# A change to a kernel

A Trainium2 kernel in Tile. Each change is traced through the code before it is run; then its result is given, and at the end why.

## The inputs

From the reference program:

~~~python
kernel_name = 'mk_adaln_d2_jaxref_r8_508d01'
~~~

The reference program's inputs, by name, type and shape:

~~~text
L0_attn_x: float32 [32, 256, 128]
L0_attn_Wq: float32 [128, 128]
L0_attn_bq: float32 [128]
L0_attn_Wk: float32 [128, 128]
L0_attn_bk: float32 [128]
L0_attn_Wv: float32 [128, 128]
L0_attn_bv: float32 [128]
L0_attn_Wo: float32 [128, 128]
L0_attn_bo: float32 [128]
L0_attn_slopes: float32 [16]
L0_ffn_router_weight: float32 [128, 16]
L0_ffn_gate_up_proj: float32 [16, 128, 128]
L0_ffn_gate_up_proj_bias: float32 [16, 128]
L0_ffn_down_proj: float32 [16, 64, 128]
L0_ffn_down_proj_bias: float32 [16, 128]
L0_c: float32 [32, 128]
L0_wmod: float32 [128, 768]
L1_attn_W_query: float32 [16, 128, 8]
L1_attn_W_key: float32 [16, 128, 8]
L1_attn_W_val: float32 [16, 128, 8]
L1_attn_W_out: float32 [16, 8, 128]
L1_ffn_router_w: float32 [16, 128]
L1_ffn_Wg: float32 [16, 128, 64]
L1_ffn_Wu: float32 [16, 128, 64]
L1_ffn_Wd: float32 [16, 64, 128]
L1_ffn_Sg: float32 [128, 256]
L1_ffn_Su: float32 [128, 256]
L1_ffn_Sd: float32 [256, 128]
L1_ffn_shared_gate_w: float32 [128, 1]
L1_c: float32 [32, 128]
L1_wmod: float32 [128, 768]
~~~

## The kernel

This version passes the check below. Parts that the changes do not touch are left out, as marked.

~~~python
import math
from contextlib import ExitStack
import concourse.bass as bass
import concourse.tile as tile
from concourse import mybir
from concourse.masks import make_identity
from concourse._compat import with_exitstack
F32 = mybir.dt.float32
U32 = mybir.dt.uint32
I32 = mybir.dt.int32
AF = mybir.ActivationFunctionType
ALU = mybir.AluOpType
AX = mybir.AxisListType
PSUM = bass.MemoryType.PSUM
B, S, D = 32, 256, 128
H, HD = 16, 8
E, FI, FS = 16, 64, 256
EPS = 1e-5
P = 128
CB = 2
CT = CB * S
NT = CT // P
NCHUNK = B // CB
NQ = S // P
G, J, R = 2, 8, 16
ST, A, W = 4, 2, 32
R_ROW, R_COL = HD, HD + 1
# ... lines 28 to 34 stand in the diff
        self.first, self.end = GROUPS[k]
        self.l = self.first // NCHUNK
        self.tokens = (self.end - self.first) * CT
        self.stride = self.tokens + P
        self.rows = E * self.stride + P
        self.tiles = 2 * self.tokens // P + E
        self.batches = self.tiles // NT
        self.gathered = self.l == 0
HR = D + 2
H_W, H_ID = D, D + 1
NOWHERE = 4 * B * S
TILES = 2 * 8 * CT // P + E
V_BQ, V_BK, V_SQ, V_SK, V_KONE, V_QONE, V_BO, V_BG, V_BU, V_SG = 0, 2, 4, 6, 8, 9, 10, 11, 19, 27
NVEC = 28
@with_exitstack
def two_layers(
# ... lines 51 to 76 left out
    wd1: bass.AP,
# ... lines 78 to 81 left out
):
    nc = tc.nc
    scale = 1.0 / math.sqrt(HD)
    const = ctx.enter_context(tc.tile_pool(name="const", bufs=1))
    def loaded(name, src, shape, eng=None):
        t = const.tile(shape, F32, tag=name, name=name)
        (eng or nc.sync).dma_start(t, src)
        return t
    xs = []
    def load_x(c):
        t = const.tile([P, NT, D], F32, tag=f"x{c}", name=f"x{c}")
        nc.sync.dma_start(t, x[c * CB : (c + 1) * CB].rearrange("b (t p) f -> p (b t) f", p=P))
        xs.append(t)
    load_x(0)
    vec = loaded("vec", vecs, [P, NVEC], nc.scalar)
    wq = [loaded("wq0", wq0, [P, G * P])]
    wk = [loaded("wk0", wk0, [P, G * P])]
# ... lines 99 to 102 left out
    groups = [Group(k) for k in range(len(GROUPS))]
    for c in range(1, NCHUNK):
        load_x(c)
    wq.append(loaded("wq1", wq1, [P, G * P]))
    wk.append(loaded("wk1", wk1, [P, G * P]))
    wv.append(loaded("wv1", wv1, [P, D]))
    wo.append(loaded("wo1", wo1, [P, D]))
    wr1g = const.tile([P, E + 1], F32, tag="wr1g", name="wr1g")
    nc.sync.dma_start(wr1g[:, :E], wr1)
    wr.append(wr1g)
    sg = loaded("sg1", sg1, [P, FS])
    su = loaded("su1", su1, [P, FS])
    sd = loaded("sd1", sd1, [P, 2, D])
    dram = ctx.enter_context(tc.tile_pool(name="dram", bufs=1, space=bass.MemoryType.DRAM))
    hs = [dram.tile([g.rows, HR], F32, tag=f"hs{g.k}", name=f"hs{g.k}") for g in groups]
    ys = [
# ... lines 119 to 121 left out
        for g in groups
    ]
    rows = [dram.tile([B, 7 * D], F32, tag=f"rows{l}", name=f"rows{l}") for l in range(2)]
    bgt = dram.tile([E, 2, FI], F32, tag="bgt", name="bgt")
    ident = const.tile([P, P], F32, tag="ident", name="ident")
    make_identity(nc, ident)
# ... lines 128 to 130 left out
    pos = passing.enter_context(tc.tile_pool(name="pass", bufs=1)).tile([P, S], F32, tag="pos", name="pos")
    nc.gpsimd.iota(pos, [[1, S]], base=0, channel_multiplier=0, allow_small_or_imprecise_dtypes=True)
    iota_e = const.tile([P, NT, E], F32, tag="iota_e", name="iota_e")
    nc.gpsimd.iota(iota_e, [[0, NT], [1, E]], base=0, channel_multiplier=0, allow_small_or_imprecise_dtypes=True)
    vaug = []
    for i in range(2):
        t = const.tile([P, NT, G * ST, A, W], F32, tag=f"vaug{i}", name=f"vaug{i}")
        nc.gpsimd.memset(t, 0.0)
        for a in range(A):
            nc.gpsimd.memset(t[:, :, :, a, a * R + HD : a * R + HD + 1], 1.0)
        vaug.append(t)
    mpad = []
    for i in range(2):
        t = const.tile([P, G, NQ, J, R], F32, tag=f"mpad{i}", name=f"mpad{i}")
        nc.gpsimd.memset(t, 0.0)
        mpad.append(t)
    bqs = const.tile([P, G], F32, tag="bqs", name="bqs")
    nc.vector.tensor_scalar(
        bqs, vec[:, V_BQ : V_BQ + G], scale, vec[:, V_QONE : V_QONE + 1], ALU.mult, ALU.add
    )
    masks = const.tile([P, A], F32, tag="masks", name="masks")
# ... lines 152 to 155 left out
    nc.vector.tensor_scalar(kones, masks, vec[:, V_KONE : V_KONE + 1], None, ALU.mult)
    chosen = const.tile([P, NCHUNK, NT, 2], F32, tag="chosen", name="chosen")
    rowed = const.tile([P, NCHUNK, 2, NT], F32, tag="rowed", name="rowed")
    kadd = const.tile([P, G, S], F32, tag="kadd", name="kadd")
    for g in range(G):
        nc.vector.tensor_scalar(
            kadd[:, g, :], pos, vec[:, V_SK + g : V_SK + g + 1], vec[:, V_BK + g : V_BK + g + 1], ALU.mult, ALU.add
# ... lines 163 to 165 left out
    part = const.tile([P, 1], F32, tag="part", name="part")
    nc.gpsimd.iota(part, [[0, 1]], base=0, channel_multiplier=1, allow_small_or_imprecise_dtypes=True)
    below = const.tile([P, P], F32, tag="below", name="below")
    nc.vector.tensor_scalar(below, pos[:, :P], part, None, ALU.is_gt)
    ebase = {}
    for s_ in sorted({g.stride for g in groups}):
        ebase[s_] = const.tile([P, NT, E], F32, tag=f"ebase{s_}", name=f"ebase{s_}")
        nc.vector.tensor_scalar(ebase[s_], iota_e, float(s_), None, ALU.mult)
    ids = const.tile([P, TILES // 2, 2], U32, tag="ids", name="ids")
    nc.gpsimd.iota(ids, [[2 * P, TILES // 2], [1, 2]], base=0, channel_multiplier=2)
    empty = const.tile([P, HR], F32, tag="empty", name="empty")
    nc.gpsimd.memset(empty, 0.0)
    nc.gpsimd.iota(empty.bitcast(U32)[:, H_ID:], [[0, 1]], base=NOWHERE, channel_multiplier=0)
    for g in groups:
        nc.sync.dma_start(hs[g.k][E * g.stride :, :], empty)
    tile0 = const.tile([E, TILES], F32, tag="tile0", name="tile0")
    nc.gpsimd.iota(tile0, [[P, TILES]], base=0, channel_multiplier=0, allow_small_or_imprecise_dtypes=True)
    upto = const.tile([E, E], F32, tag="upto", name="upto")
    nc.vector.tensor_scalar(upto, pos[:E, :E], part[:E], None, ALU.is_ge)
    nc.vector.tensor_copy(wr1g[:, E : E + 1], vec[:, V_SG : V_SG + 1])
    aT = const.tile([FI + 1, NT, P], F32, tag="aT", name="aT")
    nc.gpsimd.memset(aT[FI : FI + 1], 2.0)
    passing.close()
    mods, acts, wms = [], [], []
    with tc.tile_pool(name="mod", bufs=2) as mp, tc.tile_pool(name="modp", bufs=2, space=PSUM) as mpp:
        def finished(m, l, shape):
            for k in (1, 4):
                nc.vector.tensor_scalar(m[:, k, :], m[:, k, :], 1.0, None, ALU.add)
            for k in (2, 5):
                sgn = mp.tile(list(shape), F32, tag="sgn", name=f"sgn{l}_{k}")
                nc.vector.tensor_scalar(sgn, m[:, k, :], 0.0, 2.0, ALU.is_ge, ALU.mult)
                neg = mp.tile(list(shape), F32, tag="neg", name=f"neg{l}_{k}")
                nc.vector.tensor_scalar(neg, m[:, k, :], -1.0, 0.25, ALU.mult, ALU.max)
                mag = mp.tile(list(shape), F32, tag="mag", name=f"mag{l}_{k}")
                nc.vector.tensor_tensor(mag, m[:, k, :], neg, ALU.max)
                nc.vector.scalar_tensor_tensor(m[:, k, :], sgn, -1.0, mag, ALU.add, ALU.mult)
        for l in range(2):
# ... lines 203 to 207 left out
            nc.scalar.activation(sig, ct, AF.Tanh, scale=0.5)
            act = mp.tile([P, B], F32, tag="silu", name=f"silu{l}")
            nc.vector.tensor_scalar(sig, sig, 0.5, 0.5, ALU.mult, ALU.add)
            nc.vector.tensor_tensor(act, ct, sig, ALU.mult)
            acts.append(act)
            wms.append(wm)
# ... lines 214 to 221 left out
            mods.append(m)
        wide_ = mp.tile([P, 2, B], F32, tag="wide", name="wide")
        nc.vector.tensor_copy(wide_[:, 0, :], bvc.to_broadcast([P, B]))
        nc.vector.tensor_copy(wide_[:, 1, :], vec[:, V_BO : V_BO + 1].to_broadcast([P, B]))
        bop = mpp.tile([B, D], F32, tag="bop", name="bop")
        nc.tensor.matmul(bop, wide_[:, 0, :], wo[0], start=True, stop=False)
        nc.tensor.matmul(bop, wide_[:, 1, :], ident, start=False, stop=True)
        for l in range(2):
            ps = [mpp.tile([B, 3, D], F32, tag="rps", name=f"rps{l}_{n}") for n in range(2)]
# ... lines 231 to 238 left out
            if l == 0:
                nc.vector.tensor_tensor(r[:, 6, :], r[:, 2, :], bop, ALU.mult)
# ... lines 241 to 244 left out
        nc.tensor.transpose(bt, vec[:, V_BG : V_BG + 2 * NPAIR], ident)
        bts = mp.tile([2 * NPAIR, P], F32, tag="bts", name="bts")
        nc.scalar.copy(bts, bt)
        for n in range(2):
            for a_ in range(2):
                nc.scalar.dma_start(
                    bgt.rearrange("(q a) n i -> a n q i", a=2)[a_, n],
                    bts[n * NPAIR : (n + 1) * NPAIR, a_ * FI : (a_ + 1) * FI],
                )
    scattered = [[] for _ in groups]
    returned = [[] for _ in groups]
    def apart(ins, group, kept):
        tc.declare_no_dep(ins.ins, group=group, reason="rows of their own")
        tc.add_to_no_dep_group(group, ins.ins)
        kept.append(ins.ins)
    def behind(ins, kept):
        for k in kept:
            tc.add_manual_dep(
                ins.ins,
                k.name,
                mybir.DependencyInfo(mybir.DependencyClass.Sync, mybir.DependencyReason.DATA),
                reason="reads rows of any of them",
            )
    def per_seq(t, i):
        return t[:, i * S : (i + 1) * S]
    def of_seq(t):
        return t.rearrange("p (i n) d -> p i n d", i=CB)
    def wide_row(r):
        return r.unsqueeze(2).to_broadcast([P, CB, NT // CB, D])
# ... lines 274 to 280 stand in the diff
    small = ctx.enter_context(tc.tile_pool(name="small", bufs=2))
    expp = ctx.enter_context(tc.tile_pool(name="expp", bufs=4))
    psc = ctx.enter_context(tc.tile_pool(name="psc", bufs=1, space=PSUM))
    ppv = ctx.enter_context(tc.tile_pool(name="ppv", bufs=1, space=PSUM))
    mm = ctx.enter_context(tc.tile_pool(name="pmm", bufs=1, space=PSUM))
    pe_ = ctx.enter_context(tc.tile_pool(name="pex", bufs=1, space=PSUM))
    ctx.enter_context(
        tc.manual_schedule(engines={et.PE, et.Activation, et.DVE, et.Pool, et.SP})
    )
    qas, kas, krs, q2s, exs, pvs, cus, ctxs = {}, {}, {}, {}, {}, {}, {}, {}
    xns, hTs, cxs, ps, routes, sts, zts = {}, {}, {}, {}, {}, {}, {}
    gbs, bcs, wogs, hrows, places, slots, yts, cnts = {}, {}, {}, {}, {}, {}, {}, {}
    def unit(t):
        b, w = divmod(t, 4)
        C, w2 = divmod(b, CB * G)
        return C, w2 // G, w2 % G, w // 2, w % 2
    NU = CHUNKS * CB * G * 4
    AHEAD = 10
    def single(name):
        return mm.tile([P, CT], F32, tag="mm", name=name)
    def stats(C, ab, n):
        l, c = where(C)
        u = f"_{ab}{C}"
        if n == 0:
            st = small.tile([P, NT, 6], F32, tag=f"st{ab}", name=f"st{u}")
            mv = small.tile([P, NT, 2], F32, tag=f"mv{ab}", name=f"mv{u}")
            sts[C, ab] = st, mv
        st, mv = sts[C, ab]
        for t in range(2 * n, 2 * n + 2):
            nc.vector.bn_stats(st[:, t, :], xs[c][:, t, :])
            nc.vector.bn_aggr(mv[:, t, :], st[:, t, :])
        if n == 1:
            ve = small.tile([P, NT], F32, tag=f"ve{ab}", name=f"ve{u}")
            nc.vector.tensor_scalar(ve, mv[:, :, 1], EPS, None, ALU.add)
            sts[C, ab] = ve, mv
    def power(C, ab):
        ve, mv = sts[C, ab]
        rstd = small.tile([P, NT], F32, tag=f"rstd{ab}", name=f"rstd_{ab}{C}")
        nc.gpsimd.tensor_tensor(rstd, ve, mhalf, ALU.pow)
        sts[C, ab] = rstd, mv
    def offset(C, ab):
        rstd, mv = sts[C, ab]
        off = small.tile([P, NT], F32, tag=f"off{ab}", name=f"off_{ab}{C}")
        nc.vector.scalar_tensor_tensor(off, mv[:, :, 0], -1.0, rstd, ALU.mult, ALU.mult)
        sts[C, ab] = off, rstd
    def norm(C, ab, n):
        l, c = where(C)
        u = f"_{ab}{C}"
        if n == 0:
            xns[C, ab] = once.tile([P, NT, D], F32, tag=f"xn{ab}", name=f"xn{u}")
        off, rstd = sts[C, ab]
        for t in range(2 * n, 2 * n + 2):
            nc.scalar.activation(
                xns[C, ab][:, t, :],
                xs[c][:, t, :],
                AF.Identity,
                bias=off[:, t : t + 1],
                scale=rstd[:, t : t + 1],
            )
    def turned(xn, u):
        p = single(f"xnT{u}")
        for t in range(NT):
            nc.tensor.transpose(p[:, t * P : (t + 1) * P], xn(t), ident)
# ... lines 344 to 346 left out
    def mod_a(C):
        l, c = where(C)
        hTs[C] = once.tile([P, CT], F32, tag="hT", name=f"hT_a{C}")
        for i in range(CB):
            b = c * CB + i
            nc.scalar.activation(
                per_seq(hTs[C], i),
# ... lines 354 to 356 left out
                scale=mods[l][:, 1, b : b + 1],
            )
    def fetch_rows(C):
        l, c = where(C)
        bcs[C] = work.tile([P, CB, 3, D], F32, tag="bc", name=f"bc_{C}")
        nc.sync.dma_start(
            bcs[C].rearrange("p i k d -> p i (k d)"),
            rows[l][c * CB : (c + 1) * CB, 2 * D : 5 * D].partition_broadcast(P),
        )
        if l == 0:
            gbs[C] = once.tile([P, CB, D], F32, tag="gb", name=f"gb_{C}")
            nc.sync.dma_start(
                gbs[C], rows[l][c * CB : (c + 1) * CB, 6 * D :].partition_broadcast(P)
            )
    def add_bias(C):
        l, c = where(C)
        if l == 0:
            nc.vector.tensor_tensor(
                of_seq(xs[c]), of_seq(xs[c]), wide_row(gbs[C]), ALU.add
            )
    def gate_wo(C):
        l, c = where(C)
        wogs[C] = once.tile([P, CB, D], F32, tag="wog", name=f"wog_{C}")
        nc.gpsimd.tensor_tensor(
            wogs[C], wo[l].unsqueeze(1).to_broadcast([P, CB, D]), bcs[C][:, :, 0, :], ALU.mult
        )
    def h_rows(C):
        xn = xns[C, "b"]
        nc.gpsimd.tensor_tensor(of_seq(xn), of_seq(xn), wide_row(bcs[C][:, :, 2, :]), ALU.mult)
        hrows[C] = work.tile([P, NT, 2, HR], F32, tag="hrow", name=f"hrow_{C}")
        nc.gpsimd.tensor_tensor(
            hrows[C][:, :, 0, :D].rearrange("p (i n) d -> p i n d", i=CB),
            of_seq(xn),
            wide_row(bcs[C][:, :, 1, :]),
# ... lines 391 to 396 stand in the diff
    def turn_b(C):
        ps["tb", C] = turned(lambda t: hrows[C][:, t, 0, :D], f"_b{C}")
    def keep_h(C):
        hTs[C, "b"] = work.tile([P, CT], F32, tag="hTb", name=f"hT_b{C}")
        nc.scalar.copy(hTs[C, "b"], ps["tb", C])
    def logits(C):
        l, c = where(C)
        lp = mm.tile([P, NT, E + l], F32, tag="mm", name=f"lp_{C}")
        for t in range(NT):
            nc.tensor.matmul(
                lp[:, t, :], hTs[C, "b"][:, t * P : (t + 1) * P], wr[l], start=True, stop=True
# ... lines 408 to 414 stand in the diff
        val = small.tile([P, NT, E], F32, tag="val", name=f"val{u}")
        m8 = small.tile([P, NT, 8], F32, tag="m8", name=f"m8{u}")
        i8 = small.tile([P, NT, 8], U32, tag="i8", name=f"i8{u}")
        ix = chosen[:, c] if l == 0 else small.tile([P, NT, 2], F32, tag="ix", name=f"ix{u}")
        def two(t):
            nc.vector.max(m8[:, t, :], val[:, t, :])
            nc.vector.max_index(i8[:, t, :], m8[:, t, :], val[:, t, :])
        if l == 0:
            nc.vector.tensor_copy(val, lp)
            yield
            two(0)
            yield
            two(1)
            two(2)
            yield
            two(3)
            d = small.tile([P, NT, 2], F32, tag="d", name=f"d{u}")
            nc.vector.tensor_tensor(
                d, m8[:, :, 0:2], m8[:, :, 0:1].to_broadcast([P, NT, 2]), ALU.subtract
            )
            top = small.tile([P, NT, 2], F32, tag="top", name=f"top{u}")
            nc.scalar.activation(top, d, AF.Exp)
        else:
            lg = small.tile([P, NT, E + 1], F32, tag="lg", name=f"lg{u}")
            nc.vector.tensor_copy(lg, lp)
            yield
            mx = small.tile([P, NT, 1], F32, tag="mx", name=f"mx{u}")
            nc.vector.tensor_reduce(mx[:, :, 0], lg[:, :, :E], AX.X, ALU.max)
            df = small.tile([P, NT, E], F32, tag="df", name=f"df{u}")
            nc.vector.tensor_tensor(df, lg[:, :, :E], mx.to_broadcast([P, NT, E]), ALU.subtract)
            ex = small.tile([P, NT, E], F32, tag="exr", name=f"exr{u}")
            nc.scalar.activation(ex, df, AF.Exp)
            zt = small.tile([P, NT, 1], F32, tag="zt", name=f"zt{u}")
            nc.scalar.activation(zt, lg[:, :, E : E + 1], AF.Tanh, scale=0.5)
            yield
            zts[C] = small.tile([P, NT, 1], F32, tag="z", bufs=4, name=f"z{u}")
            nc.vector.tensor_scalar(zts[C], zt, 1.0, 0.25, ALU.add, ALU.mult)
            sm = small.tile([P, NT, 1], F32, tag="sm", name=f"sm{u}")
            nc.vector.tensor_reduce(sm[:, :, 0], ex, AX.X, ALU.add)
            nc.vector.reciprocal(sm, sm)
            nc.vector.tensor_tensor(val, ex, sm.to_broadcast([P, NT, E]), ALU.mult)
            two(0)
            yield
# ... lines 458 to 460 left out
            top = m8
        nc.vector.tensor_copy(ix, i8[:, :, 0:2])
        yield
        rs = small.tile([P, NT, 1], F32, tag="rs", name=f"rs{u}")
        nc.vector.tensor_tensor(rs, top[:, :, 0:1], top[:, :, 1:2], ALU.add)
        nc.vector.reciprocal(rs, rs)
        nc.vector.scalar_tensor_tensor(
            hrows[C][:, :, :, H_W], top[:, :, 0:2], 0.5, rs.to_broadcast([P, NT, 2]), ALU.mult, ALU.mult
        )
        oh = small.tile([P, 2, NT, E], F32, tag="oh", name=f"oh{u}")
        for n in range(2):
            nc.vector.tensor_tensor(
                oh[:, n], iota_e, ix[:, :, n : n + 1].to_broadcast([P, NT, E]), ALU.is_equal
# ... lines 474 to 479 stand in the diff
            nc.gpsimd.memset(cnt[:, 0, :], 0.0)
        else:
            nc.gpsimd.tensor_copy(cnt[:, 0, :], cnts[C - 1][:, NT, :])
        for t in range(NT):
            nc.gpsimd.tensor_tensor(cnt[:, t + 1, :], cnt[:, t, :], both[:, t, :], ALU.add)
        cnts[C] = cnt
# ... lines 486 to 502 stand in the diff
        nc.vector.tensor_reduce(sf, oh, AX.X, ALU.add)
# ... lines 504 to 509 stand in the diff
            out=hs[g.k],
            out_offset=bass.IndirectOffsetOnAxis(ap=slots[C][:, k, t : t + 1], axis=0),
            in_=hrows[C][:, t, k, :],
            in_offset=None,
            bounds_check=g.rows - 1,
# ... lines 515 to 523 stand in the diff
        return gr
    shifts, gslots = {}, {}
    def y_slots(X):
        C = X - NCHUNK
        if C < 0:
            return
        oh = small.tile([P, 2, NT, E], F32, tag="oh2", bufs=1, name=f"oh2_{C}")
        for n in range(2):
            nc.vector.tensor_tensor(
                oh[:, n],
                iota_e,
                chosen[:, C, :, n : n + 1].to_broadcast([P, NT, E]),
                ALU.is_equal,
            )
        nc.vector.tensor_tensor(
            oh,
            oh,
            shifts[group_of(C).k].unsqueeze(1).unsqueeze(1).to_broadcast([P, 2, NT, E]),
            ALU.mult,
        )
        sh = small.tile([P, 2, NT], F32, tag="sh", name=f"sh_{C}")
        nc.vector.tensor_reduce(sh, oh, AX.X, ALU.add)
        gslots[C] = small.tile([P, 2, NT], U32, tag="gslot", name=f"gslot_{C}")
        nc.vector.tensor_tensor(gslots[C], sh, rowed[:, C], ALU.add)
    def y_gather(X, k):
        C = X - NCHUNK
# ... lines 550 to 552 left out
        if k == 0:
            yts[C] = work.tile([P, NT, D], F32, tag="y", name=f"yt{C}"), gate_rows(C)
        for t in range(NT):
            ins = nc.gpsimd.indirect_dma_start(
                out=yts[C][0][:, t, :],
                out_offset=None,
                in_=ys[g.k],
                in_offset=bass.IndirectOffsetOnAxis(ap=gslots[C][:, k, t : t + 1], axis=0),
                compute_op=ALU.add if k else ALU.bypass,
            )
            if k == 0 and t == 0:
                behind(ins, returned[g.k])
            yield
# ... lines 566 to 572 stand in the diff
                ys[g.k][r0 : r0 + 2 * CT, :].rearrange("(t p k) d -> k p t d", p=P, k=2)[k],
            )
            if k == 0:
                behind(ins, returned[g.k])
# ... lines 577 to 583 stand in the diff
        nc.vector.tensor_tensor(of_seq(y), of_seq(y), wide_row(gr), ALU.mult)
        nc.vector.tensor_tensor(xs[c], y, xs[c], ALU.add)
    gathers = {}
    def y_load(X, n):
        if X < NCHUNK:
            return
        if n == 0:
            gathers[X] = [y_gather(X, k) for k in range(2)]
        for _ in range(2):
            next(gathers[X][n // 2])
    def y_add(X):
        if X >= NCHUNK:
            y_added(X - NCHUNK)
    def proj_q(C, g):
        l, c = where(C)
        ps["q", C, g] = single(f"qp_{C}_{g}")
        nc.tensor.matmul(
            ps["q", C, g], wq[l][:, g * P : (g + 1) * P], hTs[C], start=True, stop=True
        )
    def keep_q(C, g):
        l, c = where(C)
        if g == 0:
            qas[C] = work.tile([P, G, CT], F32, tag="qa", name=f"qa_{C}")
        to, of = qas[C][:, g, :], ps["q", C, g]
        if l == 0:
            nc.scalar.activation(to, of, AF.Identity, bias=bqs[:, g : g + 1], scale=scale)
        else:
            nc.scalar.mul(to, of, scale)
    def proj_k(C, g):
        l, c = where(C)
        ps["k", C, g] = single(f"kp_{C}_{g}")
        nc.tensor.matmul(
            ps["k", C, g], wk[l][:, g * P : (g + 1) * P], hTs[C], start=True, stop=True
        )
    def mask_k(C, g, of):
        for a in range(A):
            nc.scalar.activation(
# ... lines 621 to 624 left out
                scale=masks[:, a : a + 1],
            )
    def keep_k(C, g):
        l, c = where(C)
        if g == 0:
            kas[C] = work.tile([P, A, G, CT], F32, tag="ka", name=f"ka_{C}")
        of = ps["k", C, g]
# ... lines 632 to 634 left out
        krs[C, g] = once.tile([P, CT], F32, tag="kr", name=f"kr_{C}_{g}")
        nc.vector.tensor_tensor(
            krs[C, g].rearrange("p (i s) -> p i s", i=CB),
            of.rearrange("p (i s) -> p i s", i=CB),
            kadd[:, g : g + 1, :].to_broadcast([P, CB, S]),
            ALU.add,
        )
    def keep_k2(C, g):
        if where(C)[0] == 0:
            mask_k(C, g, krs[C, g])
    def proj_v(C):
        l, c = where(C)
        vp = mm.tile([P, NT, D], F32, tag="mm", name=f"vp_{C}")
        for t in range(NT):
            nc.tensor.matmul(
                vp[:, t, :], hTs[C][:, t * P : (t + 1) * P], wv[l], start=True, stop=True
            )
        ps["v", C] = vp
    def keep_v(C):
        for a in range(A):
            nc.scalar.copy(
                vaug[C % 2][:, :, :, a, a * R : a * R + HD],
                ps["v", C].rearrange("p t (g a d) -> p t g a d", a=A, d=HD)[:, :, :, a, :],
            )
    def copy_pv(C, i):
        cus[C, i] = once.tile([P, G, S], F32, tag="cu", name=f"cu_{C}_{i}")
        nc.scalar.copy(cus[C, i], pvs[C, i])
    def turn_pv(C, i):
        tp = mm.tile([P, NQ * G * J, R], F32, tag="mm", name=f"tp_{C}_{i}")
        for n in range(NQ):
            for g in range(G):
                m = (n * G + g) * J
                nc.tensor.transpose(
                    tp[:, m : m + J, :].rearrange("p j r -> p (j r)"),
                    cus[C, i][:, g, n * P : (n + 1) * P],
                    ident,
                )
        ps["tp", C, i] = tp
    def divide(C, i):
        tp = ps["tp", C, i]
        rec = small.tile([P, NQ * G * J, 1], F32, tag="rec", name=f"rec_{C}_{i}")
        nc.vector.reciprocal(rec, tp[:, :, HD : HD + 1])
        cx = once.tile([P, NQ * G * J, HD], F32, tag="cx", name=f"cx_{C}_{i}")
        nc.vector.tensor_tensor(cx, tp[:, :, 0:HD], rec.to_broadcast([P, NQ * G * J, HD]), ALU.mult)
        cxs[C, i] = cx
    def turn_ctx(C, i):
        ps["c", C, i] = single(f"cT_{C}_{i}")
        for n in range(NQ):
            nc.tensor.transpose(
                ps["c", C, i][:, n * P : (n + 1) * P],
                cxs[C, i][:, n * G * J : (n + 1) * G * J].rearrange("p g d -> p (g d)"),
                ident,
            )
    def keep_ctx(C, i):
        if i == 0:
            ctxs[C] = once.tile([P, CT], F32, tag="ctxT", name=f"ctxT_{C}")
        nc.scalar.copy(per_seq(ctxs[C], i), ps["c", C, i][:, :S])
    def proj_o(C):
        ps["y", C] = mm.tile([P, NT, D], F32, tag="mm", name=f"y_{C}")
        for t in range(NT):
            nc.tensor.matmul(
                ps["y", C][:, t, :],
                ctxs[C][:, t * P : (t + 1) * P],
                wogs[C][:, t * CB // NT, :],
# ... lines 699 to 714 left out
    def shift_q(C, i):
        q2 = work.tile([P, G, S], F32, tag="q2", name=f"q2_{C}_{i}")
# ... lines 717 to 777 left out
        C = t // 16 + dc
        if 0 <= C < CHUNKS:
            what(C, *rest)
    def pair(kind, name):
        return psc.tile([P, 2, NQ * S], F32, tag=f"sc{kind}", name=name)
    def maxima_parts(t):
        C, i, s, a, half = unit(t)
# ... lines 785 to 797 left out
        def after():
            to = mpad[i][:, s, :, 4 * half + a : 4 * half + a + 3 : 2, R_ROW]
# ... lines 800 to 808 left out
        C, i, s, a, half = unit(t)
# ... lines 810 to 828 left out
    def values(t, n):
        C, i, s, a, _ = unit(t)
        if s == 0 and a == 0 and n == 0:
            pvs[C, i] = ppv.tile([P, G, S], F32, tag="pv", name=f"pv_{C}_{i}")
# ... lines 833 to 841 left out
    def bank(n, name):
        return pe_.tile([P, CT], F32, tag=f"e{n}", name=name)
# ... lines 844 to 851 left out
    weights = {}
# ... lines 853 to 868 left out
        weights[l] = wgu.rearrange("p e n -> p (e n)"), wdd.rearrange("p e d -> p (e d)")
    tables = {}
    def table_jobs(g):
# ... lines 872 to 876 left out
        end = once.tile([E, 1], F32, tag="end", name=f"end{k}")
# ... lines 878 to 914 left out
        def looked_up(p):
# ... lines 916 to 923 left out
            if g.gathered:
                shifts[k] = small.tile([P, E], F32, tag="shift", name=f"shift{k}")
# ... lines 926 to 928 left out
        return [
            (f"count{k}", count, counted),
            (f"add{k}", add_up, added_up),
            (f"look{k}", look_up, looked_up),
        ]
    hl, es, bgs, xTs, gus, acs, yps, yws, pst, mids = {}, {}, {}, {}, {}, {}, {}, {}, {}, {}
    def load(g, b):
        k = g.k
        hl[k, b] = work.tile([P, NT, HR], F32, tag="hl", bufs=5, name=f"hl{k}_{b}")
        for q, v in enumerate(held(tables[k][:, 1, b * NT : (b + 1) * NT], et.SP, g.rows - P)):
            ins = nc.sync.dma_start(hl[k, b][:, q, :], hs[k][bass.ds(v, P), :])
            if b == 0 and q == 0:
                behind(ins, scattered[k])
    def load_bias(g, b):
        k = g.k
        if g.l == 0:
            bgs[k, b] = once.tile([1, NT, 2 * FI], F32, tag="bg", name=f"bg{k}_{b}")
            flat = bgt.rearrange("e n i -> (e n i)").rearrange("(o f) -> o f", o=1)
            for q, v in enumerate(held(tables[k][:, 0, b * NT : (b + 1) * NT], et.SP, (E - 1) * P)):
                nc.sync.dma_start(bgs[k, b][:, q, :], flat[:, bass.ds(v, P)])
    def turn(g, b):
        k = g.k
        es[k, b] = held(tables[k][:, 0, b * NT : (b + 1) * NT], et.PE, (E - 1) * P)
        p = bank("a", f"t{k}_{b}").rearrange("p (q n) -> p q n", q=NT)
        for q in range(NT):
            nc.tensor.transpose(p[:, q, :], hl[k, b][:, q, :D], ident)
        pst[k, b] = p
    def keep_turned(g, b):
        k = g.k
        xTs[k, b] = once.tile([P, NT, P], F32, tag="xT", name=f"xT{k}_{b}")
        nc.scalar.copy(xTs[k, b], pst[k, b])
    def up(g, b):
        k = g.k
        p = bank("a", f"gu{k}_{b}")
# ... lines 963 to 967 left out
        for q in range(NT):
            nc.tensor.matmul(
                gus[k, b][:, q, :],
                xTs[k, b][:, q, :],
                weights[g.l][0][:, bass.ds(es[k, b][q], P)],
# ... lines 973 to 975 left out
    def act_1(g, b):
        k = g.k
        gate, upv = gus[k, b][:, :, :FI], gus[k, b][:, :, FI:]
        s = once.tile([P, NT, FI], F32, tag="s", name=f"s{k}_{b}")
        a_ = once.tile([P, NT, FI], F32, tag="a", name=f"a{k}_{b}")
        acs[k, b] = a_
        if g.l == 0:
            g1 = once.tile([P, NT, FI], F32, tag="g1", name=f"g1{k}_{b}")
            nc.vector.tensor_scalar(g1, gate, LIMIT, None, ALU.min)
            nc.vector.tensor_scalar(a_, upv, LIMIT, -LIMIT, ALU.min, ALU.max)
            mids[k, b] = s, g1
        else:
            nc.scalar.activation(s, gate, AF.Tanh, scale=0.5)
            nc.vector.scalar_tensor_tensor(a_, s, 1.0, gate, ALU.add, ALU.mult)
            nc.vector.tensor_tensor(a_, upv, a_, ALU.mult)
    def act_1b(g, b):
        if g.l == 0:
            s, g1 = mids[g.k, b]
            nc.scalar.activation(s, g1, AF.Tanh, scale=ALPHA / 2)
    def act_2(g, b):
        if g.l == 0:
            k = g.k
            s, g1 = mids[k, b]
            nc.vector.scalar_tensor_tensor(g1, s, 1.0, g1, ALU.add, ALU.mult)
            nc.vector.scalar_tensor_tensor(acs[k, b], acs[k, b], 1.0, g1, ALU.add, ALU.mult)
    def turn_act(g, b):
        k = g.k
        p = bank("b", f"aT{k}_{b}").rearrange("p (q n) -> p q n", q=NT)
        for q in range(NT):
            nc.tensor.transpose(p[:FI, q, :], acs[k, b][:, q, :], ident)
        pst["a", k, b] = p
    def keep_act(g, b):
        nc.scalar.copy(aT[:FI], pst["a", g.k, b][:FI])
    def down(g, b):
        k = g.k
        kk = FI + 1 - g.l
        yps[k, b] = bank("b", f"y{k}_{b}").rearrange("p (q n) -> p q n", q=NT)
        for q in range(NT):
            nc.tensor.matmul(
                yps[k, b][:, q, :],
                aT[:kk, q, :],
                weights[g.l][1][:kk, bass.ds(es[k, b][q], P)],
# ... lines 1018 to 1020 left out
    def weigh(g, b):
        k = g.k
        yws[k, b] = work.tile([P, NT, D], F32, tag="yw", bufs=3, name=f"yw{k}_{b}")
        nc.vector.tensor_tensor(
            yws[k, b], yps[k, b], hl[k, b][:, :, H_W : H_W + 1].to_broadcast([P, NT, D]), ALU.mult
        )
    def give(g, b, q):
        k = g.k
        ins = nc.gpsimd.indirect_dma_start(
            out=ys[k],
            out_offset=bass.IndirectOffsetOnAxis(
                ap=hl[k, b].bitcast(U32)[:, q, H_ID : H_ID + 1], axis=0
            ),
            in_=yws[k, b][:, q, :],
            in_offset=None,
            bounds_check=2 * g.tokens - 1,
            oob_is_err=False,
        )
        apart(ins, f"give{k}", returned[k])
    def put(g, b):
        k = g.k
        ins = nc.sync.dma_start(
# ... lines 1043 to 1048 stand in the diff
        hT = hTs[C, "b"]
        def gate_job(n):
            def pe(p):
                nc.tensor.matmul(p, sg[:, n * P : (n + 1) * P], hT, start=True, stop=True)
            def others(p):
                sas[C, n] = a_ = work.tile([P, CT], F32, tag="sa", name=f"sa{C}_{n}")
                nc.scalar.activation(a_, p, AF.Tanh, scale=0.5)
                nc.vector.scalar_tensor_tensor(a_, a_, 1.0, p, ALU.add, ALU.mult)
            return (f"sg{C}_{n}", pe, others)
        def up_job(n):
            def pe(p):
                nc.tensor.matmul(p, su[:, n * P : (n + 1) * P], hT, start=True, stop=True)
            def others(p):
                nc.vector.tensor_tensor(sas[C, n], p, sas[C, n], ALU.mult)
                if n == 1:
                    sgr[C] = once.tile([P, CB, D], F32, tag="gb", name=f"sgr{C}")
                    nc.sync.dma_start(
                        sgr[C],
                        rows[l][c * CB : (c + 1) * CB, 5 * D : 6 * D].partition_broadcast(P),
                    )
            return (f"su{C}_{n}", pe, others)
        def down_pe(p):
            so = p.rearrange("p (t d) -> p t d", t=NT)
            for t in range(NT):
                for n in range(2):
                    nc.tensor.matmul(
                        so[:, t, :],
                        sas[C, n][:, t * P : (t + 1) * P],
                        sd[:, n, :],
# ... lines 1078 to 1080 left out
        def down_others(p):
            so = p.rearrange("p (t d) -> p t d", t=NT)
            o = work.tile([P, NT, D], F32, tag="sa", name=f"so_{C}")
            for t in range(NT):
                nc.vector.scalar_tensor_tensor(
                    o[:, t, :],
                    so[:, t, :],
                    zts[C][:, t, :],
                    sgr[C][:, t * CB // NT, :],
                    ALU.mult,
                    ALU.mult,
                )
            return lambda: nc.vector.tensor_tensor(xs[c], o, xs[c], ALU.add)
        return [gate_job(0), up_job(0), gate_job(1), up_job(1), (f"so{C}", down_pe, down_others)]
# ... lines 1095 to 1123 stand in the diff
            assert done[g.k] < 16 * (g.first + NCHUNK - 3) + 13, (g.k, done[g.k])
    last_of_0 = max(done[g.k] for g in groups if g.l == 0)
    plan(20, early, fetch_weights, 0)
    plan(last_of_0 + 1, early, fetch_weights, 1)
    def store(C):
        nc.sync.dma_start(
            out[(C - NCHUNK) * CB : (C - NCHUNK + 1) * CB].rearrange("b (t p) f -> p (b t) f", p=P),
            xs[C - NCHUNK],
        )
    END = 0
    out_from = 0
    for g in groups:
        if g.l == 0:
            continue
        out_from = max(out_from, done[g.k] + 1)
# ... lines 1139 to 1148 stand in the diff
        for n in range(2):
            stats(C, "a", n)
        power(C, "a")
        offset(C, "a")
        if C == 0:
            for n in range(2):
                norm(C, "a", n)
            turn_a(C)
            mod_a(C)
            for g_ in range(G):
                proj_k(C, g_)
                keep_k(C, g_)
                proj_q(C, g_)
# ... lines 1162 to 1165 left out
    for t in range(-AHEAD, END):
        place = t % 16
        m2, after2 = weigh_parts(t) if 0 <= t < NU else ([], None)
        m1, after1 = maxima_parts(t + AHEAD) if t + AHEAD < NU else ([], None)
# ... lines 1170 to 1172 left out
        if place in on_pe_mid:
            do(t, *on_pe_mid[place])
        then = [others(p) for others, p in after_job]
        after_job.clear()
        for f, args in early.get(t, ()):
            f(*args)
        for stage in on_others[place]:
# ... lines 1180 to 1186 left out
        for f in then:
            if f:
                f()
        for stage in on_others_late.get(place, ()):
            if t < 0 and stage[0] is offset and t // 16 + stage[1] == 1:
                continue
            do(t, *stage)
        for f, args in behind_.get(t, ()):
            f(*args)
        if 2 <= t <= NU + 1:
            values(t // 2 * 2 - 1, t % 2)
        if place in on_pe and not (t < 0 and on_pe[place][0] is proj_v):
            do(t, *on_pe[place])
# ... lines 1200 to 1214 stand in the diff
    f = {k: np.asarray(v) for k, v in d.items()}
    c = np.ascontiguousarray
    def heads(w):
        o = np.zeros((w.shape[0], G, J, R), np.float32)
        o[..., :HD] = w.reshape(w.shape[0], G, J, HD)
        return o.reshape(w.shape[0], G * P)
    def rows(v):
        return heads(v[None]).reshape(G, P).T
    def at(r, v):
        o = np.zeros((J, R, G), np.float32)
        o[:, r, :] = np.broadcast_to(v, (H,)).reshape(G, J).T
        return o.reshape(P, G)
    def down(w):
        return c(w.reshape(NPAIR, 2 * FI, D).transpose(1, 0, 2)).reshape(P, NPAIR * D)
# ... lines 1229 to 1231 left out
    vec[:, V_BQ : V_BQ + G] = rows(f["L0_attn_bq"])
    vec[:, V_BK : V_BK + G] = rows(f["L0_attn_bk"])
    vec[:, V_SQ : V_SQ + G] = at(R_ROW, f["L0_attn_slopes"])
    vec[:, V_SK : V_SK + G] = at(R_COL, f["L0_attn_slopes"])
    vec[:, V_KONE] = at(R_ROW, np.float32(1))[:, 0]
    vec[:, V_QONE] = at(R_COL, np.float32(1))[:, 0]
# ... lines 1238 to 1242 left out
    sel = np.zeros((NPAIR, 2, FI, E), np.float32)
# ... lines 1244 to 1246 left out
    gu = f["L0_ffn_gate_up_proj"]
    return {
# ... lines 1249 to 1261 left out
        "wg0": wide(gu[:, :, ::2]),
        "wu0": wide(gu[:, :, 1::2]),
        "wd0": down(f["L0_ffn_down_proj"]),
# ... lines 1265 to 1272 left out
        "wd1": down(f["L1_ffn_Wd"]),
# ... lines 1274 to 1277 left out
def kernel(**inputs):
# ... lines 1279 to 1289 left out
    args["out"] = nc.dram_tensor("out_0_dram", (B, S, D), F32, kind="ExternalOutput").ap()
# ... lines 1291 to 1294 left out
~~~

## The check

Each version is built for the chip and then run in the instruction-level simulator with its race detector on. The run must end, and the outputs must be finite and agree with the reference within bounds. A version can fail by a data race, a semaphore race, a deadlock, NaN or inf, wrong values, a read of memory that it has not written, or a refusal by the build. The simulator fills memory that was never written with NaN and refuses most reads of bytes that still belong to an earlier tile. Tile gives a tile its slot at its first write; tiles of one tag take their slots in the order in which the code first writes them, while other ready work may be reordered; a deadlock over slots is found when the kernel is built. The race detector takes semaphore waits and drains, with what follows from them, as order. Queue order serves between TensorE's matmuls and transposes, except in the row-tile case below; on another engine it does not order a compute instruction's write after an earlier compute instruction's read, whatever the distance. It also counts as data races, when nothing orders them, two engines on one PSUM bank and 32-partition quadrant, reads included; two matmuls from different row tiles of one tiling mode into one bank and quadrant; and two Pool instructions in which different Q7 cores both read or both write the same 16 partitions, the cores being counted from each operand's start partition. A wait on an engine's compute instruction covers its earlier compute instructions. Most reads of SBUF or PSUM bytes last written under another tensor's name are refused, padding included.

## Change 1, to the kernel above

~~~diff
--- before.py
+++ after.py
@@ -28,7 +28,8 @@
 NPAIR = E // 2
 ALPHA, LIMIT = 1.702, 7.0
 CHUNKS = 2 * NCHUNK
-GROUPS = ((0, 8), (8, 16), (16, 24), (24, 29), (29, 32))
+GROUPS = ((0, 8), (8, 16), (16, 24), (24, 29), (29, 31))
+LAST = CHUNKS - 1
 class Group:
     def __init__(self, k):
         self.k = k
@@ -274,7 +275,7 @@
     def where(C):
         return divmod(C, NCHUNK)
     def group_of(C):
-        return next(g for g in groups if g.first <= C < g.end)
+        return next((g for g in groups if g.first <= C < g.end), None)
     et = mybir.EngineType
     work = ctx.enter_context(tc.tile_pool(name="work", bufs=2))
     once = ctx.enter_context(tc.tile_pool(name="once", bufs=1))
@@ -391,6 +392,8 @@
             ALU.add,
         )
     def h_twice(C):
+        if C == LAST:
+            return
         at = (C - group_of(C).first) * NT
         nc.vector.tensor_copy(hrows[C].bitcast(U32)[:, :, :, H_ID], ids[:, at : at + NT, :])
         nc.scalar.copy(hrows[C][:, :, 1, :D], hrows[C][:, :, 0, :D])
@@ -408,7 +411,9 @@
             )
         routes[C] = router(lp, C)
     def route(C):
-        next(routes[C])
+        if C != LAST:
+            next(routes[C])
+    everyone = []
     def router(lp, C):
         l, c = where(C)
         u = f"_{C}"
@@ -474,6 +479,19 @@
             )
         yield
         both = small.tile([P, NT, E], F32, tag="both", name=f"both{u}")
+        if C == LAST:
+            every = small.tile([P, NT, E], F32, tag="at", name=f"every{u}")
+            for n, to in enumerate((every, both)):
+                nc.vector.tensor_tensor(
+                    to,
+                    oh[:, n],
+                    hrows[C][:, :, n, H_W : H_W + 1].to_broadcast([P, NT, E]),
+                    ALU.mult,
+                )
+            nc.vector.tensor_tensor(every, every, both, ALU.add)
+            everyone.append(every)
+            yield
+            return
         nc.gpsimd.tensor_tensor(both, oh[:, 0], oh[:, 1], ALU.add)
         cnt = small.tile([P, NT + 1, E], F32, tag="cnt", bufs=3, name=f"cnt{u}")
         if C == group_of(C).first:
@@ -486,17 +504,23 @@
         places[C] = oh, both
         yield
     def rank(C):
+        if C == LAST:
+            return
         rk = mm.tile([P, NT, E], F32, tag="mm", name=f"rk_{C}")
         oh, both = places[C]
         nc.tensor.matmul(rk, below, both, start=True, stop=False)
         nc.tensor.matmul(rk, ones, cnts[C][:, :NT, :], start=False, stop=True)
         ps["rk", C] = rk
     def slot_1(C):
+        if C == LAST:
+            return
         at = small.tile([P, NT, E], F32, tag="at", name=f"at_{C}")
         nc.vector.tensor_tensor(at, ps["rk", C], ebase[group_of(C).stride], ALU.add)
         oh, _ = places[C]
         nc.gpsimd.tensor_tensor(oh, oh, at.unsqueeze(1).to_broadcast([P, 2, NT, E]), ALU.mult)
     def slot_2(C):
+        if C == LAST:
+            return
         oh, _ = places[C]
         l, c = where(C)
         sf = rowed[:, c] if l == 0 else small.tile([P, 2, NT], F32, tag="sf", name=f"sf_{C}")
@@ -504,6 +528,8 @@
         slots[C] = small.tile([P, 2, NT], U32, tag="slot", name=f"slot_{C}")
         nc.vector.tensor_copy(slots[C], sf)
     def scatter(C, n):
+        if C == LAST:
+            return
         t, k = divmod(n, 2)
         g = group_of(C)
         ins = nc.gpsimd.indirect_dma_start(
@@ -515,9 +541,9 @@
             oob_is_err=False,
         )
         apart(ins, f"scatter{g.k}", scattered[g.k])
-    def gate_rows(C):
-        l, c = where(C)
-        gr = once.tile([P, CB, D], F32, tag="yg", name=f"yg{C}")
+    def gate_rows(C, tag="yg"):
+        l, c = where(C)
+        gr = once.tile([P, CB, D], F32, tag=tag, name=f"yg{C}")
         nc.sync.dma_start(
             gr, rows[l][c * CB : (c + 1) * CB, 5 * D : 6 * D].partition_broadcast(P)
         )
@@ -566,7 +592,12 @@
     def y_fetch(C):
         g = group_of(C)
         r0 = 2 * (C - g.first) * CT
-        y = [work.tile([P, NT, D], F32, tag="y", name=f"yt{C}_{k}") for k in range(2)]
+        if g is groups[-1]:
+            y = work.tile([P, A, G, CT], F32, tag="ka", name=f"yt{C}").rearrange(
+                "p a g (t d) -> (a g) p t d", d=D
+            )[:2]
+        else:
+            y = [work.tile([P, NT, D], F32, tag="y", name=f"yt{C}_{k}") for k in range(2)]
         for k in range(2):
             ins = nc.sync.dma_start(
                 y[k],
@@ -577,7 +608,8 @@
         yts[C] = y[0], gate_rows(C), y[1]
     def y_summed(C):
         y, gr, y1 = yts[C]
-        nc.gpsimd.tensor_tensor(y, y, y1, ALU.add)
+        eng = nc.vector if C >= GROUPS[-2][0] else nc.gpsimd
+        eng.tensor_tensor(y, y, y1, ALU.add)
     def y_added(C):
         l, c = where(C)
         y, gr = yts[C][:2]
@@ -1043,6 +1075,78 @@
             ys[k][b * CT : (b + 1) * CT, :].rearrange("(q p) d -> p q d", p=P), yws[k, b]
         )
         returned[k].append(ins.ins)
+    sums, dn_ps, dn_as, dn_aT, dn_pt = [], {}, {}, {}, {}
+    UNITS = [(t, part) for t in range(NT) for part in (0, 1, 2)]
+    def pairs_weights():
+        t = work.tile([P, G, CT], F32, tag="qa", name="wpairs")
+        t = t.rearrange("p g (q d) -> p (g q) d", d=D)
+        nc.sync.dma_start(t, wd1.rearrange("p (q d) -> p q d", d=D))
+        sums.append(t)
+    def dense_gates():
+        sums.append(gate_rows(LAST, "gb"))
+        sums.append(ppv.tile([P, G, S], F32, tag="pv", name="ysum").rearrange("p g (t d) -> p (g t) d", d=D))
+    def dense_up(n):
+        t, part = UNITS[n]
+        dn_ps[n] = p = pair(n % 2, f"du{n}")
+        hT = hTs[LAST, "b"][:, t * P : (t + 1) * P]
+        if part < 2:
+            for q in range(2):
+                at = (2 * part + q) * CT
+                nc.tensor.matmul(
+                    p[:, q, :], hT, weights[1][0][:, at : at + CT], start=True, stop=True
+                )
+        else:
+            for q, w in enumerate((sg, su)):
+                nc.tensor.matmul(p[:, 0, q * FS : (q + 1) * FS], hT, w, start=True, stop=True)
+    def dense_act(n):
+        t, part = UNITS[n]
+        p = dn_ps[n]
+        s = once.tile([P, CT], F32, tag="kr", name=f"ds{n}")
+        a_ = work.tile([P, G, S], F32, tag="q2", name=f"da{n}").rearrange("p g s -> p (g s)")
+        dn_as[n] = a_
+        if part < 2:
+            gu = p.rearrange("p k (e n i) -> p (k e) n i", n=2, i=FI)
+            gate, upv = gu[:, :, 0, :], gu[:, :, 1, :]
+            s, a_ = (v.rearrange("p (e i) -> p e i", i=FI) for v in (s, a_))
+            w = everyone[0][:, t, 8 * part : 8 * part + 8].unsqueeze(2).to_broadcast([P, 8, FI])
+        else:
+            gate, upv = p[:, 0, :FS], p[:, 0, FS:]
+            s, a_ = s[:, :FS], a_[:, :FS]
+            w = zts[LAST][:, t, :].to_broadcast([P, FS])
+        nc.scalar.activation(s, gate, AF.Tanh, scale=0.5)
+        nc.vector.scalar_tensor_tensor(a_, s, 1.0, gate, ALU.add, ALU.mult)
+        nc.vector.tensor_tensor(a_, upv, a_, ALU.mult)
+        nc.vector.tensor_tensor(a_, a_, w, ALU.mult)
+    def dense_turn(n):
+        m = 4 if UNITS[n][1] < 2 else 2
+        dn_pt[n] = single(f"dt{n}")
+        for q in range(m):
+            nc.tensor.transpose(
+                dn_pt[n][:, q * P : (q + 1) * P], dn_as[n][:, q * P : (q + 1) * P], ident
+            )
+    def dense_keep(n):
+        m = 4 if UNITS[n][1] < 2 else 2
+        dn_aT[n] = once.tile([P, CT], F32, tag=("ctxT", "hT")[n % 2], name=f"dT{n}")
+        nc.scalar.copy(dn_aT[n][:, : m * P], dn_pt[n][:, : m * P])
+    def dense_down(n):
+        t, part = UNITS[n]
+        w = sums[0][:, 4 * part : 4 * part + 4, :] if part < 2 else sd
+        m = 4 if part < 2 else 2
+        for q in range(m):
+            nc.tensor.matmul(
+                sums[2][:, t, :],
+                dn_aT[n][:, q * P : (q + 1) * P],
+                w[:, q, :],
+                start=(part == 0 and q == 0),
+                stop=(part == 2 and q == m - 1),
+            )
+    def dense_add(t):
+        l, c = where(LAST)
+        y = work.tile([P, NT, D], F32, tag="yw", bufs=3, name=f"dy{t}")[:, 0, :]
+        nc.vector.tensor_tensor(y, sums[2][:, t, :], sums[1][:, t * CB // NT, :], ALU.mult)
+        nc.vector.tensor_tensor(xs[c][:, t, :], y, xs[c][:, t, :], ALU.add)
+        i, n = divmod(t, NT // CB)
+        nc.sync.dma_start(out[c * CB + i, n * P : (n + 1) * P, :], xs[c][:, t, :])
     sas, sgr = {}, {}
     def shared_jobs(C):
         l, c = where(C)
@@ -1095,29 +1199,37 @@
     early, behind_, late = {}, {}, {}
     def plan(at, where_, f, *args):
         where_.setdefault(at, []).append((f, args))
-    done = {}
+    done, starts = {}, {}
     free_from = 0
     for g in groups:
-        base = max(16 * (g.end + 1) + 11, free_from)
-        base += (1 - base) % 3
+        base = max(16 * (g.end + 1) + (11 if g.k < 3 else 12), free_from)
+        if g.k < 3:
+            base += (1 - base) % 3
+        starts[g.k] = base
         for b in range(g.batches):
-            s0 = base + 3 * (b + b // 3 if g.k == 2 else b)
-            plan(s0 - (5 if b else 2), early, load, g, b)
+            if g.k < 3:
+                s0 = base + 3 * (b + b // 3 if g.k == 2 else b)
+                plan(s0 - (5 if b else 2), early, load, g, b)
+                back, end_ = 4, 6
+            else:
+                s0 = base + 2 * b
+                plan(s0 - (3 if b else 2), early, load, g, b)
+                back, end_ = 3, 5
             plan(s0 - 1, early, load_bias, g, b)
             plan(s0, late, turn, g, b)
             plan(s0 + 1, early, keep_turned, g, b)
             plan(s0 + 1, late, up, g, b)
             plan(s0 + 2, early, act_1, g, b)
             plan(s0 + 2, behind_, act_1b, g, b)
-            plan(s0 + 4, early, act_2, g, b)
-            plan(s0 + 4, late, turn_act, g, b)
-            plan(s0 + 5, early, keep_act, g, b)
-            plan(s0 + 5, late, down, g, b)
-            plan(s0 + 6, early, weigh, g, b)
+            plan(s0 + back, early, act_2, g, b)
+            plan(s0 + back, late, turn_act, g, b)
+            plan(s0 + back + 1, early, keep_act, g, b)
+            plan(s0 + back + 1, late, down, g, b)
+            plan(s0 + end_, early, weigh, g, b)
             if g.gathered:
-                plan(s0 + 6, behind_, put, g, b)
+                plan(s0 + end_, behind_, put, g, b)
             for q in range(0 if g.gathered else NT):
-                plan(s0 + (6, 7, 7, 8)[q], behind_, give, g, b, q)
+                plan(s0 + end_ + ((0, 1, 1, 2) if g.k < 3 else (0, 0, 1, 1))[q], behind_, give, g, b, q)
         free_from = s0 + 3
         done[g.k] = s0 + (6 if g.gathered else 8)
         if g.l == 0:
@@ -1139,10 +1251,28 @@
         for C in range(g.first, g.end):
             plan(out_from, behind_, y_fetch, C)
             plan(out_from + 2, behind_, y_summed, C)
-            plan(out_from + 3, behind_, y_added, C)
-            plan(out_from + 4, behind_, store, C)
+            plan(out_from + 2 if C >= GROUPS[-2][0] else out_from + 3, behind_, y_added, C)
+            plan(out_from + 3 if C >= GROUPS[-2][0] else out_from + 4, behind_, store, C)
             END = max(END, out_from + 5)
-            out_from += 2 if C >= GROUPS[-2][0] else 4
+            out_from += 1 if g is groups[-1] else 3 if C >= GROUPS[-2][0] else 4
+    plan(16 * LAST + 2, early, pairs_weights)
+    D0 = 16 * (LAST + 1) + 13
+    plan(D0 - 1, behind_, dense_gates)
+    for n in range(len(UNITS) + 2):
+        if n >= 2:
+            plan(D0 + n, late, dense_down, n - 2)
+            if UNITS[n - 2][1] == 2:
+                plan(D0 + n + 1, early, dense_add, UNITS[n - 2][0])
+        if n < len(UNITS):
+            plan(D0 + n, late, dense_up, n)
+            plan(D0 + n + 1, early, dense_act, n)
+        if 1 <= n <= len(UNITS):
+            plan(D0 + n, late, dense_turn, n - 1)
+            plan(D0 + n + 1, early, dense_keep, n - 1)
+    END = max(END, D0 + len(UNITS) + 4)
+    for at, n in ((D0, 1), (D0 + 1, 4)):
+        early.setdefault(at, [])[:0] = [(lambda: [next(routes[LAST]) for _ in range(n_)], ()) for n_ in (n,)]
+    plan(D0, behind_, lambda: next(routes[LAST]))
     jobs = []
     after_job = []
     for C in range(2):
@@ -1200,15 +1330,18 @@
         for g in groups:
             if t == 16 * (g.end + 1) + 1:
                 jobs[:0] = table_jobs(g)
-        if place == 12 and NCHUNK <= t // 16 - 1 < CHUNKS:
+        if place == 12 and NCHUNK <= t // 16 - 1 < LAST:
             jobs.extend(shared_jobs(t // 16 - 1))
         for f, args in late.get(t, ()):
             f(*args)
-        if t % 3 == 0 and jobs:
-            name, pe, others = jobs.pop(0)
-            p = bank("a", name)
-            pe(p)
-            after_job.append((others, p))
+        if jobs and (t >= NU or (t < starts[3] and t % 3 == 0)):
+            for n in range(2 if t >= NU else 1):
+                if n == 1 and not (jobs and name[:2] == "sg" and jobs[0][0][:2] == "su"):
+                    break
+                name, pe, others = jobs.pop(0)
+                p = pair((t + n) % 2, name)[:, 0, :] if t >= NU else bank("a", name)
+                pe(p)
+                after_job.append((others, p))
     assert not jobs and not after_job
 def _laid_out(d):
     import numpy as np
~~~

### Trace

1. Hunks in the diff's order.
 - `GROUPS`: the last group becomes (29, 31), and `LAST` = 31.
 - `group_of` may return None.
 - `h_twice`, `route`, `rank`, `slot_1`, `slot_2`, `scatter`: chunk 31 skipped.
 - `router`: an end for chunk 31 that writes `every` (tag "at") and `both`.
 - `gate_rows`: a tag argument.
 - `y_fetch`: the last group uses one "ka" tile in place of two "y" tiles.
 - `y_summed`: VectorE for C >= 24.
 - Dense path: tags "qa", "gb", "pv", "sc0/1", "kr", "q2", "mm", "ctxT", "hT", "yw".
 - Batch plan: step 2 instead of 3 for groups 3 and 4; `starts` is new.
 - Output plan: closer spacing for the last group, wider for group 3.
 - Dense plan from `D0`, plus direct `next(routes[LAST])`.
 - Job loop: `shared_jobs` stops before 31; jobs run only if `t >= NU or (t < starts[3] and t % 3 == 0)`.

2. Constants. CT = 512, NT = 4, NCHUNK = 16, CHUNKS = 32, NU = 32*2*2*4 = 512. Group 2: base 16*25+11 = 411, and (1-411)%3 = 1 gives 412. Its tiles are 2*4096/128+16 = 80, so 20 batches. The last has s0 = 412+3*(19+6) = 487, and free_from = 490. Group 3: base = max(16*30+12, 490) = 492, so `starts[3]` = 492. It has 56 tiles and 14 batches; last s0 = 518, free_from = 521. Group 4: base = max(524, 521) = 524, 32 tiles, 8 batches, last s0 = 538.

3. Are group 3's tables ready for its load? `table_jobs` enter at t = 481 and are popped at 483, 486 and 489. `looked_up` runs at 490 in `then = [others(p) ...]`, before `early` at 490, where `load(3, 0)` is planned (492-2). The visible order suffices unless a deferred function finishes the table; the body of `looked_up` is partly left out. Group 4's jobs enter at 513 and its load is at 522, so that one closes.

4. `y_fetch` view: [P, 2, 2, 512] to "(a g) p t d". The strides of a and g merge (1024 and 512), and `[:2]` picks a=0, g=0 and 1. Each `y[k]` is [p, t, d], with partitions first. Only chunks 29 and 30 use it, and "ka" has two slots. "yg" has one slot: fetch(30) is written a trip before `y_added(29)`. SP then waits for VectorE, whose inputs for 29 were issued earlier. No cycle appears from this pair.

5. `y_summed` and `y_added` on VectorE take SBUF tiles that all start at partition 0. The Trainium skill's hang condition needs two SBUF inputs in different quadrants, so it does not apply.

6. Dense accumulation in "ysum": `start` is set only at part 0, q 0 of each t. Does the start of t=1 clear the bits of t=0 in the bank? t=0 has finished its 4+4+2 matmuls by then, since UNITS run part by part. The PSUM page's rule clears bits, not data, so the sum stays. Units: 12, at D0 = 525 to 536.

7. Router for 31: with `route` skipped, one `next` at 525, four at 526 and one in `behind_` at 525 make six. Yields in the l=1 branch include omitted lines 458 to 460, so the total cannot be completed here. `everyone[0]` is first read by `dense_act(0)` at 526; the resumes are put at the head of `early[526]`, before it.

8. The job loop. How long do shared jobs of chunk 28 wait? `shared_jobs(C)` is called when place == 12 and t//16-1 == C, so C=27 enters at 460 and its five jobs pop at 462, 465, 468, 471 and 474. C=28 enters at 476. Popped: `sg28_0` at 477 and `su28_0` at 480. At 481 `jobs[:0] = table_jobs(g)` puts three jobs in front; these take 483, 486 and 489. The next multiple of 3 is 492, and `t < starts[3]` is 492 < 492, false. Left: `sg28_1`, `su28_1`, `so28`. Nothing pops from 492 to 511. The first chance is t = 512, where the pair loop takes `sg28_1` and `su28_1`.

9. What do those two still hold? Both PE closures read `hT = hTs[C, "b"]`, written by `keep_h` into `work.tile([P, CT], F32, tag="hTb", ...)`. `work` has `bufs=2` and this tile gives no other count. So hTb(28) and hTb(30) share a slot, and the tile of 28 is released only after `su28_1` at 512.

10. When is hTb(30) first written? `shared_jobs(30)` is called at t = 16*31+12 = 508, and its body evaluates `hTs[C, "b"]` at once. So `keep_h(30)` has been emitted by trip 508. It is `nc.scalar.copy(hTs[C, "b"], ps["tb", C])`, on Activation. That copy must wait for matmul `su28_1`, emitted on PE at trip 512.

11. Can PE reach `su28_1` while Activation stands at `keep_h(30)`? `manual_schedule` names PE and Activation, so each is taken to keep the written order. At trip 512, `values(511, 0)` is emitted before the job block (`if 2 <= t <= NU + 1`). It needs unit 511's weights, processed from trip 511 on. The lines with the exponentials are left out, so their engine is not printed. A second link is printed: `mm` has one slot per tag. `turn_b(30)` writes the "mm" tile "xnT_b30", whose reader is `keep_h(30)`. Any later `single` or "mm" tile on PE, such as `logits(30)`, `turn_pv`, `turn_ctx` or `proj_o`, waits for that read.

12. Is such an "mm" tile on PE before 512? Chunk 31's attention runs in trips 496 to 511, and its first sequence (i = 0) ends near 503. The exact places of `turn_pv(31, 0)` and `logits(30)` are in omitted lines, but four or more trips of PE work with one "mm" slot separate 508 from 512. `logits(30)` reads hTb(30) itself and feeds a router chain, which must precede group 4's table count at 513. The cycle is then: `keep_h(30)` waits for `su28_1`; `su28_1` stands behind `logits(30)` or `values` on PE; those wait for `keep_h(30)` or for Activation work queued behind it.

13. Did the old loop avoid it? It popped at every multiple of 3: `sg28_1` at 492, `su28_1` at 495 and `so28` at 498. Chunk 29 entered at 492 and ended its hT reads with `su29_1` at 510, before `keep_h(31)` by the same placing. The gate at `starts[3]` breaks that rhythm. Chunk 29's jobs are also held past 512, so hTb(31) has the same kind of delayed release.

14. Weighing. The dense path, the views and the PSUM starts show no fault in the printed lines; the count of `next` calls stays partly open. The gate holding chunk 28's last hT readers for 20 trips, against a two-slot tag rewritten by 508, gives a cross-engine slot cycle. It does not depend on timing and would be met when the kernel is built. The forecast is a deadlock over the "hTb" slots.

Verdict before the run: it deadlocks (chance of passing: 10 in 100).

### Result

The version deadlocked.

~~~text
DeadlockException: Deadlock detected!
Tile hT_b30_21993 (needed by I-21994, InstTensorCopy from kernel.py::404) is waiting for a slot of tag 'hTb' of pool 'work' (bufs=2); all of that tag's slots are held by hT_b28_20238, hT_b29_21066.
Tile hl3_11_22166 (needed by I-22176, InstDMACopy from kernel.py::971) is waiting for a slot of tag 'hl' of pool 'work' (bufs=5); all of that tag's slots are held by hl3_10_22049, hl3_6_21604, hl3_7_21714, hl3_8_21831, hl3_9_21935.
If the tiles on a line above must be live at the same time, raise bufs= for their tag or give some of them another tag.
  line 1424, in kernel: with _tile.TileContext(nc) as tc:
~~~

## Trying a fix

Step 10 found this fault: hT_b30 needs one of two "hTb" slots, still held by hT_b28 and hT_b29 because step 8's gate delays `su28_1` to 512. The "hl" line likely follows. Chunk 30 can borrow chunk 30's old "ka" slot, idle until `y_fetch`.

~~~diff
--- before.py
+++ after.py
@@ -401,5 +401,6 @@
         ps["tb", C] = turned(lambda t: hrows[C][:, t, 0, :D], f"_b{C}")
     def keep_h(C):
-        hTs[C, "b"] = work.tile([P, CT], F32, tag="hTb", name=f"hT_b{C}")
+        tag = "ka" if C == LAST - 1 else "hTb"
+        hTs[C, "b"] = work.tile([P, CT], F32, tag=tag, name=f"hT_b{C}")
         nc.scalar.copy(hTs[C, "b"], ps["tb", C])
     def logits(C):
~~~

Chunk 30's attention ends near trip 497, so its "ka" slot is free by 507; the next "ka" request comes at 547. The jobs of 28 and 29 last read "hTb" at 512 and 518, before chunk 31's copy, placed 16 trips after chunk 30's. No SBUF is added. The risk is a second fault in the dense tail or the output plan, hidden until now. Chance of passing: 77 in 100.

The patched version passed the check.

The pass confirms that chunk 30's copy no longer waits for chunk 28's jobs, and the "hl" line went with that wait; the patched version was not run on a chip. "delays `su28_1` to 512" is false: 516. "at 512 and 518" is false: 516 and 519. Both stay before chunk 31's copy. The readers of the "ka" tiles and the places of `keep_k` and `keep_h` stand in left-out lines, so the try's trips 497 and 507 were inferred. The patch cures the fault and keeps the gate, giving up only a "ka" slot idle until 547.

## Why change 1 failed

A rotating slot's last reader must not stand, in written engine order, behind work that waits for that slot's next writer. The code's `manual_schedule` sets this. Activation issues `keep_turned(3, 8)` at 509, behind `keep_h(30)`; PE's `up(3, 8)`, also at 509, needs it and stands before chunk 28's last read at 516. The older kernel popped at every multiple of three, putting that read at 498.

On a chip. The build stops while the instructions are being ordered, so no program exists and nothing reaches a chip.

The trace in hindsight. The forecast of a deadlock was right. Steps 8 to 10 decided it, and their trips 476, 492 and 508 recount correctly.

Step 8 is false in its pops: it leaves out the backlog from group 2's table jobs, put in front at 401. Chunk 27's jobs pop at 465 to 477 and `sg28_0` at 480; `su28_0` is also left at 492 and goes alone at 512. Group 4's table jobs take 513 to 515. The trip 512 for `su28_1` in steps 8 to 10, which steps 11 and 12 go on using, should be 516, and so should step 8's 512 for `sg28_1`; the 20 trips of step 14 are 18 for `su28_1` against the old schedule. Step 13's old trips are false too: `sg28_1`, `su28_1` and `so28` came at 495, 498 and 501, and `su29_1` at 513.

Step 12 rested on left-out lines and a guess for the closing link: "`su28_1` stands behind `logits(30)` or `values` on PE". Printed lines give a firm one, `keep_turned(3, 8)` and `up(3, 8)`.

Step 13's worry about hTb(31) is harmless: `su29_1` is popped at 519, and the patched version passed with that tile still in "hTb".

That pass also settles step 7's open `next` count and step 3's table timing. The `y_fetch` view of step 4 and the PSUM starts of step 6 stand in it.

To carry over. When a change postpones queued jobs under a fixed per-engine order, find the last reader of each rotating tile and check that it is still issued before the write that needs its slot, or that nothing ahead of that reader depends on the write or on work behind it.
